# A change to a kernel

A Trainium2 kernel in raw Bass. Each change is traced through the code before it is run; then its result is given, and at the end why.

## The inputs

From the reference program:

~~~python
kernel_name = 'mk_decoder_postln_d2_seqx_r8_daa6f8'
~~~

The reference program's inputs, by name, type and shape:

~~~text
x: float32 [64, 64, 128]
ctx_1024: float32 [64, 64, 128]
mask_BxS2_bk0: bool [64, 64]
L0_attn_Wq: float32 [128, 128]
L0_attn_bq: float32 [128]
L0_attn_Wk: float32 [128, 128]
L0_attn_bk: float32 [128]
L0_attn_Wv: float32 [128, 128]
L0_attn_bv: float32 [128]
L0_attn_Wo: float32 [128, 128]
L0_attn_bo: float32 [128]
L0_attn_rel_bias: float32 [16, 257]
L0_xattn_Wq: float32 [128, 128]
L0_xattn_Wk: float32 [128, 128]
L0_xattn_Wv: float32 [128, 128]
L0_xattn_Wo: float32 [128, 128]
L0_ffn_Ws1: float32 [128, 64]
L0_ffn_Ws2: float32 [64, 128]
L0_ffn_W1: float32 [8, 128, 64]
L0_ffn_W2: float32 [8, 64, 128]
L0_ffn_Wr: float32 [128, 8]
L1_attn_proj_mat: float32 [8, 128]
L1_attn_Wq: float32 [128, 128]
L1_attn_bq: float32 [128]
L1_attn_Wk: float32 [128, 128]
L1_attn_bk: float32 [128]
L1_attn_Wv: float32 [128, 128]
L1_attn_bv: float32 [128]
L1_attn_Wo: float32 [128, 128]
L1_attn_bo: float32 [128]
L1_xattn_g1: float32 [128]
L1_xattn_b1: float32 [128]
L1_xattn_g2: float32 [128]
L1_xattn_b2: float32 [128]
L1_xattn_Wq: float32 [128, 1024]
L1_xattn_Wkv: float32 [128, 2048]
L1_xattn_Wout: float32 [1024, 128]
L1_ffn_norm1_w: float32 [128]
L1_ffn_w1: float32 [512, 128]
L1_ffn_act_scale: float32 [1]
L1_ffn_act_bias: float32 [1]
L1_ffn_norm2_w: float32 [512]
L1_ffn_w2: float32 [128, 512]
~~~

## The kernel

This version passes the check below. Parts that the changes do not touch are left out, as marked.

~~~python
from contextlib import ExitStack
import numpy as np
import concourse.bass as bass
from concourse import mybir
F32 = mybir.dt.float32
BF16 = mybir.dt.bfloat16
I32 = mybir.dt.int32
ALU = mybir.AluOpType
ACT = mybir.ActivationFunctionType
AX = mybir.AxisListType
P = 128
S = 64
B = 64
H = 16
DH = 8
NT = B * S // P
T = 4
# ... lines 18 to 22 left out
CONST = {"ident": P, "headmask": H, "cos": S, "sin": S}
# ... lines 24 to 37 left out
class Count:
    def __init__(self, i, per):
        self.i, self.per = i, per
    def __call__(self, n):
        assert 1 <= n <= self.per
        return self.i * self.per + n
# ... lines 44 to 53 left out
def residual_step(nc, c, norm, step, tile, t, branch, x):
    step(nc.vector.tensor_tensor(norm.sums[:, t, :], branch, x, ALU.add))
# ... lines 56 to 58 left out
def residual_group(nc, c, norm, step, i, branch, x):
    step(nc.vector.tensor_tensor(norm.sums[:, :, :], branch, x, ALU.add))
    for t in range(T):
        last = nc.vector.bn_stats(norm.stats[:, t, :], norm.sums[:, t, :])
# ... lines 63 to 65 left out
        last = nc.vector.bn_aggr(norm.moments[:, t, :], norm.stats[:, t, :])
# ... lines 67 to 70 left out
def attention_phase(nc, ctx, c, name, cross):
    sb = lambda n, shape, dt=F32: ctx.enter_context(nc.sbuf_tensor(f"{name}_{n}", shape, dt))
# ... lines 73 to 75 left out
    stream, moments, rstd, ps = c["stream"], c["moments"], c["rstd"], c["psum"]
    pre = "c_" if cross else "a_"
    scale = float(DH) ** -0.5
# ... lines 79 to 95 left out
    names = ("staged xT_ps xT_sb proj_ps proj_sb v_ps v_sb kx scores softening shifted exped pT_ps pT_sb pv_ps inverse "
# ... lines 97 to 99 left out
    with nc.Block() as block:
# ... lines 101 to 108 left out
        def _(pe):
            def columns_of(g):
                pe.wait_ge(s["staged"], Count(g, 1)(1))
                for t in range(T):
                    last = nc.tensor.transpose(ps[:, 0, t * P:(t + 1) * P], xs[:, t, :], k("ident"))
                last.then_inc(s["xT_ps"], 1)
# ... lines 115 to 119 left out
            def project_in(g):
                pe.wait_ge(s["xT_sb"], Count(g, 1)(1))
# ... lines 122 to 129 left out
            def values(g):
# ... lines 131 to 136 left out
                last.then_inc(s["v_ps"], 1)
            def scores(g, t):
# ... lines 139 to 142 left out
                elif t == 1:
                    pe.wait_ge(s["v_sb"], Count(g, 1)(1))
# ... lines 145 to 208 left out
        def _(act):
            def columns_of(g):
                act.wait_ge(s["xT_ps"], Count(g, 1)(1))
                nc.scalar.copy(xT[:, :], ps[:, 0, :]).then_inc(s["xT_sb"], 1)
# ... lines 213 to 215 left out
            def project_in(g):
                if not cross:
                    act.wait_ge(s["proj_ps"], Count(g, 1)(1))
                    nc.scalar.activation(KT[:, :], ps[:, 0, :], ACT.Identity, bias=w("a_bk")).then_inc(s["proj_sb"], 1)
                    nc.scalar.activation(QT[:, :], ps[:, 1, :], ACT.Identity, bias=c["bq_scaled"][:, :],
                                         scale=scale).then_inc(s["proj_sb"], 1)
            def exponent(g, t):
                act.wait_ge(s["shifted"], Count(g, T)(t + 1))
                nc.scalar.activation(prob[:, t % 2, :, :], prob[:, t % 2, :, :], ACT.Exp,
                                     scale=scale if cross else 1.0).then_inc(s["exped"], 1)
# ... lines 226 to 253 left out
        def _(dve):
            def stage(g):
                for t in range(T):
                    tile = g * T + t
                    last = nc.vector.tensor_scalar(xs[:, t, :], stream[:, bass.ds(tile, 1), :],
                                                   moments[:, bass.ds(tile, 1), 0], rstd[:, bass.ds(tile, 1)],
                                                   ALU.subtract, ALU.mult)
                last.then_inc(s["staged"], 1)
                dve.wait_ge(s["staged"], Count(g, 1)(1))
                if cross:
                    nc.vector.tensor_scalar(stream[:, bass.ds(g * T, T), :], xs[:, :, :], 1.0, None, ALU.mult)
                else:
                    nc.vector.tensor_tensor(stream[:, bass.ds(g * T, T), :], xs[:, :, :],
                                            w("a_bo").unsqueeze(1).to_broadcast([P, T, P]), ALU.add)
            def rope(g):
                dve.wait_ge(s["proj_ps"], Count(g, 1)(1))
                for n, tab in enumerate(("cos", "sin", "cos", "sin")):
# ... lines 271 to 274 left out
            def values(g):
                dve.wait_ge(s["v_ps"], Count(g, 1)(1))
                for q in range(2):
                    for par in range(2):
# ... lines 279 to 282 left out
                        else:
                            bv = w("a_bv")[par * S:(par + 1) * S, :].rearrange("p (j e d) -> p j e d", e=2, d=DH)[:, :, par, :]
                            last = nc.vector.tensor_tensor(dst, src, bv.unsqueeze(1).to_broadcast([S, 4, PAIRS, DH]), ALU.add)
                last.then_inc(s["v_sb"], 1)
            def soften(g, t):
# ... lines 288 to 292 left out
                if not cross:
                    step(nc.vector.tensor_tensor(prob[:, t % 2, :, :], sc, c["relbias"][:, :, :], ALU.add))
                    sc = prob[:, t % 2, :, :]
                step(nc.vector.tensor_reduce(top[:, t % 2, :], sc, AX.X, ALU.max))
                nc.vector.tensor_tensor(prob[:, t % 2, :, :], sc, top[:, t % 2, :].unsqueeze(2).to_broadcast([P, H, S]),
                                        ALU.subtract).then_inc(s["shifted"], 1)
# ... lines 299 to 339 left out
        def _(pool):
            def keys(g, t):
                if t == 0:
                    if cross:
                        pool.wait_ge(s["roped"], Count(g, 1)(1))
                        nc.gpsimd.tensor_tensor(KT[:, :], ropes[:, 2, :], ropes[:, 3, :], ALU.add).then_inc(s["proj_sb"], 1)
                        nc.gpsimd.tensor_tensor(QT[:, :], ropes[:, 0, :], ropes[:, 1, :], ALU.add).then_inc(s["proj_sb"], 1)
# ... lines 347 to 364 left out
def stage_tiles(nc, c, xs, i):
    for t in range(T):
        tile = i * T + t
        last = nc.vector.tensor_scalar(xs[:, t, :], c["stream"][:, bass.ds(tile, 1), :], c["moments"][:, bass.ds(tile, 1), 0],
                                       c["rstd"][:, bass.ds(tile, 1)], ALU.subtract, ALU.mult)
    return last
def experts_phase(nc, ctx, c, name):
    sb = lambda n, shape, dt=F32: ctx.enter_context(nc.sbuf_tensor(f"{name}_{n}", shape, dt))
    s = {n: c["sem"](f"{name}_{n}") for n in (
        "staged xT_ps xT_sb logits_ps pad_zero gap expgap prob up pick relu_done gated hidden down_ps down_sb y_ps "
        "steps tile_done turn_done").split()}
    w, ps = c["w"], c["psum"]
# ... lines 377 to 384 left out
    with nc.Block() as block:
        @block.tensor
        def _(pe):
            pe.wait_ge(s["pad_zero"], 1)
            with pe.Fori(0, G) as i:
                one, up, down = Count(i, 1), Count(i, C + 1), Count(i, C)
                pe.wait_ge(s["staged"], one(1))
                for t in range(T):
                    last = nc.tensor.transpose(ps[:, 0, t * P:(t + 1) * P], xs[:, t, :], c["const"]("ident"))
                last.then_inc(s["xT_ps"], 1)
                pe.wait_ge(s["xT_sb"], one(1))
# ... lines 396 to 414 left out
                raise_(1)
                pick(0)
                pick(1)
                for n in range(C + 1):
                    if n + 2 < C + 1:
                        raise_(n + 2)
                    if n + 2 < C:
                        pick(n + 2)
                    pe.wait_ge(s["hidden"], up(n + 1))
                    last = nc.tensor.matmul(ps[:, 6, :], w("e_w2")[:, n * P:(n + 1) * P], hid[:, n, :],
                                            start=(n == 0), stop=(n == C))
                last.then_inc(s["down_ps"], 1)
                pe.wait_ge(s["down_sb"], one(1))
                for t in range(T):
                    last = nc.tensor.transpose(ps[:, 7, t * P:(t + 1) * P], yT[:, t * P:(t + 1) * P], c["const"]("ident"))
                last.then_inc(s["y_ps"], 1)
                pe.wait_ge(s["turn_done"], one(1))
        @block.scalar
        def _(act):
            with act.Fori(0, G) as i:
                one, up, down = Count(i, 1), Count(i, C + 1), Count(i, C)
                act.wait_ge(s["xT_ps"], one(1))
                nc.scalar.copy(xT[:, :], ps[:, 0, :]).then_inc(s["xT_sb"], 1)
                act.wait_ge(s["gap"], one(1))
                nc.scalar.activation(gap[:, :], gap[:, :], ACT.Exp).then_inc(s["expgap"], 1)
                def relu_of(n):
                    rows = P if n < C else F
                    act.wait_ge(s["up"], up(n + 1))
                    if 2 <= n < C:
                        act.wait_ge(s["gated"], down(n - 1))
                    nc.scalar.activation(relu[0:rows, n % 2, :], ps[0:rows, 2 + n % 2, :], ACT.Relu).then_inc(s["relu_done"], 1)
                relu_of(0)
                for n in range(C + 1):
                    if n + 1 <= C:
                        if n + 1 == C:
                            act.wait_ge(s["gated"], down(C - 1))
                        relu_of(n + 1)
                    if n < C:
                        act.wait_ge(s["gated"], down(n + 1))
                        nc.scalar.activation(hid[:, n, :], gated[:, n % 2, :], ACT.Square).then_inc(s["hidden"], 1)
                    else:
                        act.wait_ge(s["relu_done"], up(C + 1))
                        nc.scalar.activation(hid[0:F, n, :], relu[0:F, n % 2, :], ACT.Square).then_inc(s["hidden"], 1)
                act.wait_ge(s["down_ps"], one(1))
                nc.scalar.copy(yT[:, :], ps[:, 6, :]).then_inc(s["down_sb"], 1)
                act.wait_ge(s["turn_done"], one(1))
        @block.vector
        def _(dve):
            nc.vector.memset(hid[:, C, :], 0.0).then_inc(s["pad_zero"], 1)
            with dve.Fori(0, G) as i:
                one, up, down = Count(i, 1), Count(i, C + 1), Count(i, C)
                step = Chain(dve, s["steps"], i, STEPS)
                stage_tiles(nc, c, xs, i).then_inc(s["staged"], 1)
                dve.wait_ge(s["logits_ps"], one(1))
                nc.vector.tensor_scalar(logits[:, :, :], ps[:, 1, 0:T * E].rearrange("p (t e) -> p t e", e=E), 1.0, None, ALU.mult)
                for t in range(T):
                    last = nc.vector.max(best[:, t, :], ps[:, 1, t * E:(t + 1) * E])
                step(last)
                nc.vector.tensor_tensor(gap[:, :], best[:, :, 1], best[:, :, 0], ALU.subtract).then_inc(s["gap"], 1)
                step(nc.vector.tensor_tensor(chosen[:, :, :], logits[:, :, :], best[:, :, 0:1].to_broadcast([P, T, E]), ALU.is_equal))
                dve.wait_ge(s["expgap"], one(1))
                step(nc.vector.tensor_scalar(gap[:, :], gap[:, :], 1.0, None, ALU.add))
                step(nc.vector.reciprocal(gap[:, :], gap[:, :]))
                step(nc.vector.tensor_scalar(gap[:, :], gap[:, :], 1.0, None, ALU.is_ge))
                nc.vector.tensor_tensor(prob[:, :, :, :], chosen[:, :, :].unsqueeze(3).to_broadcast([P, T, E, F]),
                                        gap[:, :].unsqueeze(2).unsqueeze(3).to_broadcast([P, T, E, F]), ALU.mult).then_inc(s["prob"], 1)
                for n in range(C):
                    dve.wait_ge(s["relu_done"], up(n + 1))
                    dve.wait_ge(s["pick"], down(n + 1))
                    if n >= 2:
                        dve.wait_ge(s["hidden"], up(n - 1))
                    nc.vector.tensor_tensor(gated[:, n % 2, :], ps[:, 4 + n % 2, :], relu[:, n % 2, :], ALU.mult).then_inc(s["gated"], 1)
                for t in range(T):
                    if t == 0:
                        dve.wait_ge(s["y_ps"], one(1))
                    residual_step(nc, c, norm, step, i * T + t, t, ps[:, 7, t * P:(t + 1) * P], xs[:, t, :]).then_inc(s["tile_done"], 1)
                dve.wait_ge(s["tile_done"], Count(i, T)(T))
                assert step.n == STEPS, step.n
                keep_moments(nc, c, norm, i).then_inc(s["turn_done"], 1)
                dve.wait_ge(s["turn_done"], one(1))
# ... lines 495 to 501 stand in the diff
    Q4 = H // 4
    UNIT = 1024
    KU = H * M // UNIT
    UPG = T * KU + Q4 * 2
    MAGIC = 1.5 * 2.0 ** 23
    TWO_PI, HALF_PI = 6.2831850, 1.5707962
    xs, xT, norm = sb("xs", [P, T, P]), sb("xT", [P, T * P]), Norm(sb)
# ... lines 509 to 514 stand in the diff
    kvs = sb("kvs", [P, Q4, 2, M])
    kvm = sb("kvm", [P, T, Q4, 2, P])
    oT, yT = sb("oT", [P, Q4, T * P]), sb("yT", [P, T * P])
    half_pi, qb, vb = sb("half_pi", [P, 1]), sb("qb", [P, 1]), sb("vb", [P, P])
    kb = sb("kb", [P, 1])
    turn_scale = float(DH) ** -0.5 / (2 * np.pi)
    with nc.Block() as block:
        @block.tensor
        def _(pe):
            def columns_of(g):
                pe.wait_ge(s["staged"], Count(g, 1)(1))
                for t in range(T):
                    last = nc.tensor.transpose(ps[:, 6, t * P:(t + 1) * P], xs[:, t, :], c["const"]("ident"))
                last.then_inc(s["xT_ps"], 1)
            def keys_and_values(g):
                pe.wait_ge(s["xT_sb"], Count(g, 1)(1))
                nc.tensor.matmul(ps[:, 7, :], w("f_wk"), xT[:, :], start=True, stop=True).then_inc(s["k_ps"], 1)
                for t in range(T):
                    last = nc.tensor.matmul(ps[:, 6, t * P:(t + 1) * P], xT[:, t * P:(t + 1) * P], w("f_wv"), start=True, stop=True)
                last.then_inc(s["v_ps"], 1)
            def queries(g):
                pe.wait_ge(s["k_sb"], Count(g, 1)(1))
                nc.tensor.matmul(ps[:, 7, :], w("f_wq"), xT[:, :], start=True, stop=True).then_inc(s["q_ps"], 1)
            def angles(g, n):
                unit = Count(g, UPG)
                if n == 0:
                    pe.wait_ge(s["k_sb"], Count(g, 1)(1))
                if n == T * KU:
                    pe.wait_ge(s["q_sb"], Count(g, 1)(1))
                if n >= 2:
                    pe.wait_ge(s["reduced"], unit(n - 1))
                for q in range(2):
                    out = ps[:, 2 * (n % 2) + q, :]
                    if n < T * KU:
                        t, u = divmod(n, KU)
                        h = u * 8 + q * 4
                        last = nc.tensor.matmul(out, kT[:, t * P:(t + 1) * P], projX[:, h:h + 4, :], start=True, stop=True)
# ... lines 552 to 569 stand in the diff
                    pe.wait_ge(s["kvT_sb"], Count(g, T)(t))
                for q in range(Q4):
                    for e in range(2):
                        n = 2 * q + e
                        last = nc.tensor.transpose(ps[:, 6 + n // 4, (n % 4) * P:(n % 4 + 1) * P], kvs[:, q, e, :], c["const"]("ident"))
                last.then_inc(s["kvT_ps"], 1)
            def outputs(g, q):
                pe.wait_ge(s["feats"], Count(g, UPG)(T * KU + 2 * q + 2))
                if q == 0:
                    pe.wait_ge(s["kvT_sb"], Count(g, T)(T))
                if q >= 2:
                    pe.wait_ge(s["o_sb"], Count(g, Q4)(q - 1))
                for t in range(T):
                    for e in range(2):
                        for r in range(4):
                            last = nc.tensor.matmul(ps[32 * r:32 * r + 32, 4 + q % 2, t * P:(t + 1) * P],
                                                    kvm[:, t, q, e, 32 * r:32 * r + 32], qf[:, q % 2, r, e, t * P:(t + 1) * P],
                                                    start=(e == 0), stop=(e == 1))
                last.then_inc(s["o_ps"], 1)
            def combine(g):
                for par in range(2):
                    for q in range(Q4):
                        if par == 0:
                            pe.wait_ge(s["o_sb"], Count(g, Q4)(q + 1))
                        at = (par * Q4 + q) * P
                        toks = oT[:, q, :].rearrange("p (t b s) -> p t b s", b=2, s=S)[:, :, par, :]
                        last = nc.tensor.matmul(ps[:, 6, par * 256:(par + 1) * 256], w("f_wo")[:, at:at + P], toks,
                                                start=(q == 0), stop=(q == Q4 - 1))
                last.then_inc(s["y_ps"], 1)
                pe.wait_ge(s["yT_sb"], Count(g, 1)(1))
                for t in range(T):
                    last = nc.tensor.transpose(ps[:, 7, t * P:(t + 1) * P], yT[:, t * P:(t + 1) * P], c["const"]("ident"))
                last.then_inc(s["yt_ps"], 1)
# ... lines 603 to 613 stand in the diff
                            angles(g, n)
# ... lines 615 to 620 stand in the diff
                    if ahead and q == 1:
                        keys_and_values(g + 1)
                    if ahead and q == 2:
                        queries(g + 1)
                    outputs(g, q)
                if ahead:
                    pe.wait_ge(s["v_sb"], Count(g + 1, 1)(1))
                    pe.wait_ge(s["q_sb"], Count(g + 1, 1)(1))
                combine(g)
                if ahead:
                    pe.wait_ge(s["out_read"], Count(g, 1)(1))
            pe.wait_ge(s["consts"], 6)
            columns_of(0)
            keys_and_values(0)
            queries(0)
            angles(0, 0)
            angles(0, 1)
            with pe.Fori(0, G - 1) as g:
                main(g, True)
            main(G - 1, False)
        @block.scalar
        def _(act):
            nc.scalar.mul(qb[:, :], w("f_bq"), turn_scale).then_inc(s["consts"], 1)
            nc.scalar.mul(kb[:, :], w("f_bk"), turn_scale).then_inc(s["consts"], 1)
            nc.scalar.mul(vb[:, :], w("f_bv"), 1.0 / M).then_inc(s["consts"], 1)
            act.wait_ge(s["consts"], 6)
# ... lines 647 to 652 stand in the diff
                if n < T * KU:
                    if n >= 2 and n % KU == 0:
                        act.wait_ge(s["kv_ps"], Count(g, T)(n // KU))
                    sin, cos = feats[:, n % 2, :, 1, :], feats[:, n % 2, :, 0, :]
                    view = lambda a: a.rearrange("p (h m) -> p h m", m=M)
                else:
                    v = n - T * KU
                    if v >= 4 and v % 2 == 0:
                        act.wait_ge(s["o_ps"], Count(g, Q4)(v // 2 - 1))
# ... lines 662 to 668 stand in the diff
                act.wait_ge(s["kv_ps"], Count(g, T)(t + 1))
                if t >= 1:
                    act.wait_ge(s["kvT_ps"], Count(g, T)(t))
# ... lines 672 to 677 stand in the diff
                    if ahead and n == T * KU + 1:
                        columns_of(g + 1)
                act.wait_ge(s["y_ps"], Count(g, 1)(1))
                nc.scalar.copy(yT[:, :].rearrange("p (t b s) -> p b t s", b=2, s=S),
                               ps[:, 6, :].rearrange("p (b t s) -> p b t s", b=2, s=S)).then_inc(s["yT_sb"], 1)
            columns_of(0)
            with act.Fori(0, G - 1) as g:
                main(g, True)
            main(G - 1, False)
        @block.vector
        def _(dve):
            nc.vector.memset(half_pi[:, :], HALF_PI).then_inc(s["consts"], 1)
            nc.vector.memset(vS[:, :, :, :], 0.0).then_inc(s["consts"], 1)
            dve.wait_ge(s["consts"], 6)
            def stage(g):
                stage_tiles(nc, c, xs, g).then_inc(s["staged"], 1)
                dve.wait_ge(s["staged"], Count(g, 1)(1))
                nc.vector.tensor_tensor(c["stream"][:, bass.ds(g * T, T), :], xs[:, :, :],
                                        w("f_bo").unsqueeze(1).to_broadcast([P, T, P]), ALU.add)
            def keys(g):
                dve.wait_ge(s["k_ps"], Count(g, 1)(1))
                nc.vector.tensor_scalar(kT[:, :], ps[:, 7, :], turn_scale, kb[:, :], ALU.mult, ALU.add).then_inc(s["k_sb"], 1)
            def values(g):
                dve.wait_ge(s["v_ps"], Count(g, 1)(1))
                for b in range(2):
                    half = slice(b * S, (b + 1) * S)
                    last = nc.vector.scalar_tensor_tensor(
                        vS[half, :, :, b * DH:(b + 1) * DH], ps[half, 6, :].rearrange("p (t h d) -> p t h d", h=H, d=DH), 1.0 / M,
                        vb[half, :].rearrange("p (h d) -> p h d", d=DH).unsqueeze(1).to_broadcast([S, T, H, DH]), ALU.mult, ALU.add)
                last.then_inc(s["v_sb"], 1)
            def queries(g):
# ... lines 709 to 721 stand in the diff
            def keep_kv(g, t):
                dve.wait_ge(s["kvT_ps"], Count(g, T)(t + 1))
                nc.vector.tensor_copy(kvm[:, t, :, :, :], ps[:, 6:8, :].rearrange("p a (b e m) -> p (a b) e m", b=2, e=2)).then_inc(s["kvT_sb"], 1)
            def keep_o(g, q):
                dve.wait_ge(s["o_ps"], Count(g, Q4)(q + 1))
                nc.vector.tensor_copy(oT[:, q, :], ps[:, 4 + q % 2, :]).then_inc(s["o_sb"], 1)
            def main(g, ahead):
                for n in range(2, UPG + (2 if ahead else 0)):
                    if n < UPG:
                        reduce_(g, n, Count(g, UPG)(n + 1))
                    else:
                        dve.wait_ge(s["feats"], Count(g, UPG)(n - 1))
                        reduce_(g + 1, n - UPG, Count(g + 1, UPG)(n - UPG + 1))
                    if n < T * KU and n % 2 == 1 and n >= 5:
                        keep_kv(g, (n - 5) // 2)
                    v = n - T * KU
                    if v == 0:
                        keep_kv(g, T - 2)
                        if ahead:
                            stage(g + 1)
                    if v == 2:
                        keep_kv(g, T - 1)
                    if ahead and v == 5:
                        keys(g + 1)
                        values(g + 1)
                    if v >= 4 and v % 2 == 0 and v < 8:
                        keep_o(g, v // 2 - 2)
                    if ahead and v == 7:
                        queries(g + 1)
                keep_o(g, Q4 - 2)
                keep_o(g, Q4 - 1)
                dve.wait_ge(s["yt_ps"], Count(g, 1)(1))
                residual_group(nc, c, norm, Chain(dve, s["steps"], g, 3), g, ps[:, 7, :].rearrange("p (t d) -> p t d", d=P),
                               c["stream"][:, bass.ds(g * T, T), :]).then_inc(s["out_read"], 1)
            stage(0)
            keys(0)
            values(0)
            queries(0)
            reduce_(0, 0, 1)
            reduce_(0, 1, 2)
            with dve.Fori(0, G - 1) as g:
                main(g, True)
            main(G - 1, False)
        @block.gpsimd
        def _(pool):
            nc.gpsimd.tensor_tensor(projX[:, :, :], w("f_proj").unsqueeze(1).to_broadcast([P, H, M]),
                                    c["const"]("headmask").unsqueeze(2).to_broadcast([P, H, M]), ALU.mult).then_inc(s["consts"], 1)
def latents_phase(nc, ctx, c, name):
    sb = lambda n, shape, dt=F32: ctx.enter_context(nc.sbuf_tensor(f"{name}_{n}", shape, dt))
    s = {n: c["sem"](f"{name}_{n}") for n in (
        "mats_in ab_ps ab_sb stats2 root2 ctx_in prep prep_steps consts staged scaled latT_ps latT_sb ctxT_ps XT_sb X_ps X_sb "
        "th_ps th_sb th16 rough top diag scores exped sums share px_ps px_sb recip y_ps yT_sb yt_ps steps out_read prep0 prep1 prep2 taken XT16").split()}
    w, ps = c["w"], c["psum"]
    norm = Norm(sb)
    lat, cx = sb("lat", [P, T, P]), sb("cx", [P, T, P])
    momc = sb("momc", [P, NT, 2])
    rstd2, rstdc = sb("rstd2", [P, NT]), sb("rstdc", [P, NT])
    keep, drop, bias = sb("keep", [P, NT]), sb("drop", [P, NT]), sb("bias", [P, B])
    A, N = sb("A", [P, H, P]), sb("N", [P, H, P])
    ident, ident16 = c["const"]("ident"), c["ident16"]
    ones16, ones32 = sb("ones16", [P, P], BF16), sb("ones32", [P, P])
    with ExitStack() as early:
        load = lambda n, shape, dt=F32: early.enter_context(nc.sbuf_tensor(f"{name}_{n}", shape, dt))
        mats = load("mats", [P, 4, PAIRS, P])
        cs = load("cs", [P, NT, P])
        mask = load("mask", [P, NT + B], mybir.dt.uint8)
        stats, momt = load("stats2", [P, T, 6]), load("momt", [P, T, 2])
        with nc.Block() as block:
            @block.sync
            def _(sp):
                sp.dma_start(mats[:, :, :, :], c["l_mats"]).then_inc(s["mats_in"], 16)
                sp.dma_start(mask[:, :], c["mask"]).then_inc(s["mats_in"], 16)
                sp.dma_start(cs[:, :, :], c["ctx"]).then_inc(s["ctx_in"], 16)
            @block.tensor
            def _(pe):
                pe.wait_ge(s["mats_in"], 32)
                for h in range(H):
                    if h == 8:
                        pe.wait_ge(s["ab_sb"], 4)
                    par = h % 2
# ... lines 802 to 808 left out
            def _(act):
                for q in range(2):
                    act.wait_ge(s["ab_ps"], q + 1)
                    for par in range(2):
                        heads = slice(8 * q + par, 8 * q + 8, 2)
                        nc.scalar.activation(A[:, heads, :], ps[:, par, :].rearrange("p (h d) -> p h d", d=P), ACT.Copy,
                                             scale=0.125).then_inc(s["ab_sb"], 1)
# ... lines 816 to 820 left out
            def _(dve):
# ... lines 822 to 825 left out
                nc.vector.tensor_scalar(drop[:, :], mask[:, 0:NT], -1.0, 1.0, ALU.mult, ALU.add)
                nc.vector.tensor_scalar(bias[:, :], mask[:, NT:NT + B], 1e30, 1e30, ALU.mult, ALU.subtract)
# ... lines 828 to 831 left out
                nc.vector.tensor_scalar(rstd2[:, :], rstd2[:, :], LN_EPS, None, ALU.add)
# ... lines 833 to 844 left out
                nc.vector.tensor_scalar(rstdc[:, :], momc[:, :, 1], LN_EPS, None, ALU.add).then_inc(s["stats2"], 1)
# ... lines 846 to 865 left out
    with nc.Block() as block:
# ... lines 867 to 873 left out
        def _(pe):
            def heads(g, gathered):
                one, head = Count(g, 1), Count(g, H)
                pe.wait_ge(s["staged"], one(1))
# ... lines 878 to 970 left out
        def _(act):
# ... lines 972 to 982 left out
            def main(g):
                batch = Count(g, GB)
                for b in range(GB):
# ... lines 986 to 988 left out
                    nc.scalar.activation(prob[:, b % 4, :, :], ps[:, 2:4, :], ACT.Exp,
                                         bias=bias_now[:, b:b + 1]).then_inc(s["exped"], 1)
# ... lines 991 to 1001 left out
        def _(dve):
            def prepare(g, after):
# ... lines 1004 to 1006 left out
                for t in range(T):
                    tile = g * T + t
                    nc.vector.tensor_scalar(lat[:, t, :], c["stream"][:, bass.ds(tile, 1), :], c["moments"][:, bass.ds(tile, 1), 0],
                                            rstd2[:, bass.ds(tile, 1)], ALU.subtract, ALU.mult)
                    nc.vector.tensor_scalar(xs[:, t, :], c["stream"][:, bass.ds(tile, 1), :], c["moments"][:, bass.ds(tile, 1), 0],
                                            c["rstd"][:, bass.ds(tile, 1)], ALU.subtract, ALU.mult)
                for t in range(T):
                    tile = g * T + t
                    last = nc.vector.tensor_scalar(cx[:, t, :], craw[:, t, :], momc[:, bass.ds(tile, 1), 0],
                                                   rstdc[:, bass.ds(tile, 1)], ALU.subtract, ALU.mult)
# ... lines 1017 to 1064 left out
            nc.vector.tensor_scalar(bias_now[:, :], bias[:, 0:GB], 1.0, None, ALU.mult)
            heads(0, None)
            start(0)
            with dve.Fori(0, G - 1) as g:
                main(g, True)
                dve.wait_ge(s["exped"], Count(g, GB)(GB))
                nc.vector.tensor_scalar(bias_now[:, :], bias[:, bass.ds((g + 1) * GB, GB)], 1.0, None, ALU.mult)
# ... lines 1072 to 1079 left out
        def _(pool):
            wide = lambda a: a.unsqueeze(1).to_broadcast([P, T, P])
            group = lambda a, g: a[:, bass.ds(g * T, T)].unsqueeze(2).to_broadcast([P, T, P])
            def prepare(g, part):
# ... lines 1084 to 1088 left out
                elif part == 2:
                    pool.wait_ge(s["prep0"], Count(g, 1)(1))
                    nc.gpsimd.tensor_tensor(lat[:, :, :], gx[:, 0, :, :], wide(w("l_b2")), ALU.add)
                elif part == 3:
                    nc.gpsimd.tensor_tensor(cx[:, :, :], gx[:, 1, :, :], wide(w("l_b1")), ALU.add).then_inc(s["prep1"], 1)
# ... lines 1094 to 1098 left out
                elif part == 6:
                    pool.wait_ge(s["prep2"], Count(g, 1)(1))
                    nc.gpsimd.tensor_tensor(cx[:, :, :], gx[:, 0, :, :], gx[:, 1, :, :], ALU.add).then_inc(s["staged"], 1)
# ... lines 1102 to 1135 left out
def bitlinear_phase(nc, ctx, c, name):
    sb = lambda n, shape, dt=F32: ctx.enter_context(nc.sbuf_tensor(f"{name}_{n}", shape, dt))
    s = {n: c["sem"](f"{name}_{n}") for n in (
        "mags mag_ps quant ws_ready staged ss1 root1 x_ready x_ps x_sb h_ps r_sb h_sb g_sb ss2 root2 q_ready q_ps q_sb y_ps "
        "tile_done turn_done steps wsteps taken out1").split()}
    w, ps = c["w"], c["psum"]
    HID = 512
    HC = HID // P
    MAGIC = 1.5 * 2.0 ** 23
# ... lines 1145 to 1157 left out
    def quantise(link, values, out, scales, deqs, biggest, width, weight_mean):
# ... lines 1159 to 1166 left out
        return nc.vector.tensor_scalar(out, values, MAGIC, MAGIC, ALU.add, ALU.subtract)
    with nc.Block() as block:
        def down(pe, per_tile, t):
            pe.wait_ge(s["q_sb"], per_tile(t + 1))
# ... lines 1171 to 1176 left out
        def _(pe):
# ... lines 1178 to 1180 left out
            with pe.Fori(0, G) as i:
# ... lines 1182 to 1191 left out
                for t in range(T):
                    if t >= 2:
                        pe.wait_ge(s["q_sb"], per_tile(t - 1))
# ... lines 1195 to 1197 left out
                    last.then_inc(s["q_ps"], 1)
# ... lines 1199 to 1203 left out
        def _(act):
            with act.Fori(0, G) as i:
                one, per_tile = Count(i, 1), Count(i, T)
                act.wait_ge(s["staged"], one(1))
# ... lines 1208 to 1211 left out
                nc.scalar.activation(ss1[:, :], ss1[:, :], ACT.Sqrt, bias=eps[:, :], scale=1.0 / P).then_inc(s["root1"], 1)
                act.wait_ge(s["x_ps"], one(1))
                nc.scalar.copy(xiT[:, :], ps[:, 0, :]).then_inc(s["x_sb"], 1)
                for t in range(T):
                    act.wait_ge(s["h_ps"], per_tile(t + 1))
                    nc.scalar.activation(r[:, t, :], ps[:, 1 + t, :], ACT.Relu, scale=deq[:, t:t + 1]).then_inc(s["r_sb"], 1)
# ... lines 1218 to 1226 left out
                nc.scalar.activation(ss2[:, :], ss2[:, :], ACT.Sqrt, bias=eps[:, :], scale=1.0 / HID).then_inc(s["root2"], 1)
                for t in range(T):
                    act.wait_ge(s["q_ps"], per_tile(t + 1))
                    nc.scalar.copy(hiT[:, t % 2, :], ps[:, 5 + t % 2, :]).then_inc(s["q_sb"], 1)
                act.wait_ge(s["turn_done"], one(1))
        @block.vector
        def _(dve):
# ... lines 1234 to 1236 left out
            for n in range(2):
                last = nc.vector.tensor_reduce(mags[:, n:n + 1], raw[n], AX.X, ALU.add, apply_absolute_value=True)
# ... lines 1239 to 1245 left out
            early(nc.vector.tensor_scalar(wtmp[:, :, :], wtmp[:, :, :], MAGIC, MAGIC, ALU.add, ALU.subtract))
            nc.vector.tensor_scalar(wq[:, :, :], wtmp[:, :, :], -1.0, 1.0, ALU.max, ALU.min).then_inc(s["quant"], 1)
            dve.wait_ge(s["quant"], 1)
            with dve.Fori(0, G) as i:
# ... lines 1250 to 1252 left out
                stage_tiles(nc, c, xs, i).then_inc(s["staged"], 1)
# ... lines 1254 to 1258 left out
                for t in range(T):
                    dve.wait_ge(s["h_sb"], per_tile(t + 1))
                    nc.vector.tensor_scalar(hh[:, t, :], r[:, t, :], w("b_as"), w("b_ab"), ALU.mult, ALU.add).then_inc(s["g_sb"], 1)
# ... lines 1262 to 1274 left out
def norm_phase(nc, ctx, c, name):
# ... lines 1276 to 1278 left out
    with nc.Block() as block:
        @block.vector
        def _(dve):
            nc.vector.tensor_scalar(rstd[:, :], c["moments"][:, :, 1], LN_EPS, None, ALU.add).then_inc(var_ready, 1)
# ... lines 1283 to 1288 left out
def output_phase(nc, ctx, c, out):
# ... lines 1290 to 1293 left out
    with nc.Block() as block:
        @block.vector
        def _(dve):
            with dve.Fori(0, NT) as i:
                nc.vector.tensor_scalar(y[:, bass.ds(i, 1), :], c["stream"][:, bass.ds(i, 1), :], c["moments"][:, bass.ds(i, 1), 0],
                                        c["rstd"][:, bass.ds(i, 1)], ALU.subtract, ALU.mult).then_inc(normed, 1)
# ... lines 1300 to 1305 left out
def build(nc, ins, out, upto=6, start=0):
# ... lines 1307 to 1309 left out
    with ExitStack() as ctx:
        sb = lambda n, shape, dt=F32: ctx.enter_context(nc.sbuf_tensor(n, shape, dt))
# ... lines 1312 to 1357 left out
        for n, phase in enumerate(phases[:upto]):
# ... lines 1359 to 1362 left out
            with ExitStack() as own:
                phase(own)
                norm_phase(nc, own, c, f"n{n}")
                phase_end()
        early_room.close()
        with ExitStack() as own:
            output_phase(nc, own, c, out)
def laid_out(inp):
# ... lines 1371 to 1406 left out
    t = {
        "ident": np.eye(P), "headmask": np.arange(P)[:, None] // DH == np.arange(H), "cos": np.cos(angle),
        "sin": np.where(d[:, None] < DH // 2, -np.sin(angle), np.sin(angle)),
# ... lines 1410 to 1427 left out
~~~

## The check

Each version is built for the chip and then run in the instruction-level simulator with its race detector on. The run must end, and the outputs must be finite and agree with the reference within bounds. A version can fail by a data race, a semaphore race, a deadlock, NaN or inf, wrong values, a read of memory that it has not written, or a refusal by the build. The simulator fills memory that was never written with NaN and refuses most reads of bytes that still belong to an earlier tile.

## Change 1, to the kernel above

~~~diff
--- before.py
+++ after.py
@@ -495,7 +495,7 @@
 def fourier_phase(nc, ctx, c, name):
     sb = lambda n, shape, dt=F32: ctx.enter_context(nc.sbuf_tensor(f"{name}_{n}", shape, dt))
     s = {n: c["sem"](f"{name}_{n}") for n in (
-        "consts staged xT_ps xT_sb k_ps k_sb v_ps v_sb q_ps q_sb z_ps reduced rounded wrapped feats kv_ps kv_sb kvT_ps kvT_sb o_ps o_sb "
+        "consts staged xT_ps xT_sb k_ps k_sb v_ps v_sb q_ps q_sb z_ps reduced rounded whole wrapped feats kv_ps kv_sb kvT_ps kvT_sb o_ps o_sb "
         "y_ps yT_sb yt_ps steps out_read").split()}
     w, ps = c["w"], c["psum"]
     M = 128
@@ -509,6 +509,8 @@
     qT, kT = sb("qT", [P, T * P]), sb("kT", [P, T * P])
     projX = sb("projX", [P, H, M])
     vS = sb("vS", [P, T, H, 32])
+    rounded = sb("rounded", [P, UNIT])
+    BY_SCALAR = (2, 5, 8, 10, 12, 14)
     whole, frac, wrap = sb("whole", [P, UNIT]), sb("frac", [P, 2, UNIT]), sb("wrap", [P, 2, UNIT])
     feats = sb("feats", [P, 2, 8, 2, M])
     qf = sb("qf", [P, 2, 4, 2, T * P])
@@ -552,18 +554,18 @@
                     else:
                         last = nc.tensor.matmul(out, projX[:, 2 * (n - T * KU) + q, :], qT[:, :], start=True, stop=True)
                 last.then_inc(s["z_ps"], 1)
-            def key_values(g, t):
-                if t >= 1:
+            def key_values(g, t, u):
+                if t >= 1 and u == 0:
                     pe.wait_ge(s["kv_sb"], Count(g, T)(t))
-                for u in range(KU):
-                    pe.wait_ge(s["feats"], Count(g, UPG)(t * KU + u + 1))
-                    if t == 0 and u == 0:
-                        pe.wait_ge(s["v_sb"], Count(g, 1)(1))
-                    for h in range(8 * u, 8 * u + 8):
-                        q, r = divmod(h, 4)
-                        last = nc.tensor.matmul(ps[32 * r:32 * r + 32, 4 + q // 2, (q % 2) * 256:(q % 2 + 1) * 256],
-                                                vS[:, t, h, :], feats[:, (t * KU + u) % 2, h % 8, :, :], start=True, stop=True)
-                last.then_inc(s["kv_ps"], 1)
+                pe.wait_ge(s["feats"], Count(g, UPG)(t * KU + u + 1))
+                if t == 0 and u == 0:
+                    pe.wait_ge(s["v_sb"], Count(g, 1)(1))
+                for h in range(8 * u, 8 * u + 8):
+                    q, r = divmod(h, 4)
+                    last = nc.tensor.matmul(ps[32 * r:32 * r + 32, 4 + q // 2, (q % 2) * 256:(q % 2 + 1) * 256],
+                                            vS[:, t, h, :], feats[:, (t * KU + u) % 2, h % 8, :, :], start=True, stop=True)
+                if u == KU - 1:
+                    last.then_inc(s["kv_ps"], 1)
             def turn_key_values(g, t):
                 pe.wait_ge(s["kv_sb"], Count(g, T)(t + 1))
                 if t >= 1:
@@ -603,11 +605,11 @@
             def main(g, ahead):
                 for t in range(T):
                     angles(g, 2 * t + 2)
-                    key_values(g, t)
+                    key_values(g, t, 0)
                     angles(g, 2 * t + 3)
+                    key_values(g, t, 1)
                     if t >= 1:
                         turn_key_values(g, t - 1)
-                turn_key_values(g, T - 1)
                 for q in range(Q4):
                     for n in (T * KU + 2 * q + 2, T * KU + 2 * q + 3):
                         if n < UPG:
@@ -615,6 +617,8 @@
                         elif ahead:
                             pe.wait_ge(s["reduced"], Count(g, UPG)(n - 1))
                             angles(g + 1, n - UPG)
+                    if q == 0:
+                        turn_key_values(g, T - 1)
                     if ahead and q == 0:
                         pe.wait_ge(s["kvT_sb"], Count(g, T)(T))
                         columns_of(g + 1)
@@ -647,6 +651,13 @@
             def columns_of(g):
                 act.wait_ge(s["xT_ps"], Count(g, 1)(1))
                 nc.scalar.copy(xT[:, :], ps[:, 6, :]).then_inc(s["xT_sb"], 1)
+            def round_(g, n):
+                unit = Count(g, UPG)
+                act.wait_ge(s["z_ps"], unit(n + 1))
+                if n > BY_SCALAR[0]:
+                    act.wait_ge(s["reduced"], unit(max(m for m in BY_SCALAR if m < n) + 1))
+                nc.scalar.activation(rounded[:, :], ps[:, 2 * (n % 2):2 * (n % 2) + 2, :].rearrange("p a b -> p (a b)"),
+                                     ACT.Copy, bias=MAGIC).then_inc(s["rounded"], 1)
             def features(g, n):
                 unit = Count(g, UPG)
                 act.wait_ge(s["reduced"], unit(n + 1))
@@ -662,7 +673,7 @@
                     h = (v % 2) * 2
                     sin, cos = qf[:, (v // 2) % 2, h:h + 2, 1, :], qf[:, (v // 2) % 2, h:h + 2, 0, :]
                     view = lambda a: a.rearrange("p (h m) -> p h m", h=2)
-                nc.scalar.activation(sin, view(frac[:, n % 2, :]), ACT.Sin, scale=TWO_PI)
+                nc.scalar.activation(sin, view(frac[:, n % 2, :]), ACT.Sin, scale=-TWO_PI if n in BY_SCALAR else TWO_PI)
                 act.wait_ge(s["wrapped"], unit(n + 1))
                 nc.scalar.activation(cos, view(wrap[:, n % 2, :]), ACT.Sin, bias=half_pi[:, :], scale=-TWO_PI).then_inc(s["feats"], 1)
             def keep_kv(g, t):
@@ -672,6 +683,8 @@
                 nc.scalar.copy(kvs[:, :, :, :], ps[:, 4:6, :].rearrange("p a (b e m) -> p (a b) e m", b=2, e=2)).then_inc(s["kv_sb"], 1)
             def main(g, ahead):
                 for n in range(UPG):
+                    if n + 2 in BY_SCALAR:
+                        round_(g, n + 2)
                     features(g, n)
                     if n <= T * KU and n % 2 == 0 and n >= 2:
                         keep_kv(g, n // 2 - 1)
@@ -709,13 +722,21 @@
                 dve.wait_ge(s["q_ps"], Count(g, 1)(1))
                 nc.vector.tensor_scalar(qT[:, :], ps[:, 7, :], turn_scale, qb[:, :], ALU.mult, ALU.add).then_inc(s["q_sb"], 1)
             def reduce_(g, n, unit):
-                dve.wait_ge(s["z_ps"], unit)
                 z = ps[:, 2 * (n % 2):2 * (n % 2) + 2, :].rearrange("p a b -> p (a b)")
-                nc.vector.tensor_scalar(whole[:, :], z, MAGIC, MAGIC, ALU.add, ALU.subtract).then_inc(s["rounded"], 1)
-                dve.wait_ge(s["rounded"], unit)
+                if n in BY_SCALAR:
+                    dve.wait_ge(s["rounded"], Count(g, len(BY_SCALAR))(BY_SCALAR.index(n) + 1))
+                else:
+                    dve.wait_ge(s["z_ps"], unit)
+                    own = Count(g, UPG - len(BY_SCALAR))(n + 1 - sum(m < n for m in BY_SCALAR))
+                    nc.vector.tensor_scalar(whole[:, :], z, MAGIC, MAGIC, ALU.add, ALU.subtract).then_inc(s["whole"], 1)
+                    dve.wait_ge(s["whole"], own)
                 if n >= 2:
                     dve.wait_ge(s["feats"], Count(g, UPG)(n - 1))
-                nc.vector.tensor_tensor(frac[:, n % 2, :], z, whole[:, :], ALU.subtract).then_inc(s["reduced"], 1)
+                if n in BY_SCALAR:
+                    nc.vector.scalar_tensor_tensor(frac[:, n % 2, :], rounded[:, :], MAGIC, z, ALU.subtract, ALU.subtract
+                                                   ).then_inc(s["reduced"], 1)
+                else:
+                    nc.vector.tensor_tensor(frac[:, n % 2, :], z, whole[:, :], ALU.subtract).then_inc(s["reduced"], 1)
                 dve.wait_ge(s["reduced"], unit)
                 nc.vector.tensor_scalar(wrap[:, n % 2, :].bitcast(I32), frac[:, n % 2, :].bitcast(I32), 0x7FFFFFFF, None,
                                         ALU.bitwise_and).then_inc(s["wrapped"], 1)
~~~

### Trace

**Step 1, hunks in order.**
- Semaphore list: adds `whole`. `rounded` keeps its name.
- Buffers: a [P, 1024] fp32 SBUF tensor `rounded` (4 KiB per partition) and the tuple `BY_SCALAR = (2, 5, 8, 10, 12, 14)`.
- PE `key_values(g, t, u)` does one unit per call. It touches banks 4 and 5, `kv_sb`, `feats`, `v_sb` and `kv_ps`.
- PE `main`: `angles(2t+3)` is between the two halves. `turn_key_values(g, T - 1)` moves into the q loop at q == 0 (banks 6 and 7).
- ACT gets `round_`: it reads z banks 0-1 or 2-3, writes `rounded`, and waits on `z_ps` and `reduced`.
- ACT `features`: the sine scale is negated for the tuple's units.
- ACT `main`: `round_(g, n + 2)` is issued before `features(g, n)`.
- DVE `reduce_`: two paths, with semaphores `rounded` (by ACT) and `whole` (by DVE).

**Step 2, constants.** M=128, KU=16*128/1024=2, UPG=8+8=16, and G is presumably 32/4=8. The tuple has 6 members, so 10 units stay on DVE.

**Step 3, counts of the new semaphores.** `own` is n+1 minus the number of members below n. For n=0,1,3,4,6,7,9,11,13,15 it gives 1,2,3,4,5,6,7,8,9,10, exactly the increments per group. Units 0 and 1 of group g+1 run at the end of `main(g)` as `reduce_(g + 1, ...)`, so they wait for (g+1)*10+1 and +2, following the tenth. `rounded` gets 6 increments per group from ACT in the order 2,5,8,10,12,14, and DVE waits for indices 1..6 in that order. Each semaphore has one incrementing engine, so no wait can be met by another's increment.

**Step 4, arithmetic.** ACT writes fl(z + MAGIC), the ScalarE page's single-rounding affine, so `rounded` holds MAGIC + round(z). DVE computes (rounded - MAGIC) - z = round(z) - z, the negative of the usual fraction. The sine takes `scale=-TWO_PI`, restoring the sign. The cosine uses `wrap`, which has the sign bit cleared by 0x7FFFFFFF, so it does not depend on sign. The range stays within half a turn. Values agree for both kinds of unit, and in `features(g, n)` n is always the unit's own number.

**Step 5, operand legality.** `scalar_tensor_tensor` has `rounded` in SBUF and z in PSUM: one PSUM tensor input, both from partition 0. Its argument order matches the one in `values`. The ACT Copy reads two fp32 banks into SBUF with an immediate bias. Copy with an immediate scale already stands in the latents phase; the affine with bias is what the ScalarE page gives for an ACTIVATE, adding a constant included. Does the tensor's name clash with the semaphore's? Latents already has a semaphore and a tensor both called `stats2` under one prefix.

**Step 6, lifetime of `rounded`.** For n=5 ACT waits `reduced` unit(3), which is unit 2's read. n=8 waits unit(6), n=10 unit(9), n=12 unit(11), n=14 unit(13). For n=2 no such wait exists: can it overwrite unit 14's value of the previous group? ACT first ran `features(g-1, 15)`, which waits `reduced` for unit 15, and DVE's unit 14 read is behind an earlier value of the same semaphore. The wrap-around is ordered. DVE never reads before the write, by `dve.wait_ge(s["rounded"], ...)`.

**Step 7, z banks.** PE refills unit n's banks for n+2 only after `reduced` of n. For a member, that increment follows DVE's wait on `rounded`, so ACT's read is complete too. ACT and DVE on the same bank: in a member unit DVE reads z only after ACT has finished. DVE's previous read of that bank pair, unit n-2, ended before PE wrote z(n). DVE dropped its own `z_ps` wait there, but ACT's wait precedes `rounded`. No PSUM collision arises here.

**Step 8, ACT ahead of PE: is there a cycle?** `round_(n+2)` blocks ACT before features(n), so PE must reach angles(n+2) with only features up to n-1.
- n=0, z2: angles(2) opens `main` and needs reduced(0).
- n=3, z5: ahead of it are key_values(0,1) (features 1), key_values(1,0) (features 2, kv_sb 1 from ACT's keep_kv(0) at n=2). Unit 3 needs features 1.
- n=6, z8: key_values(2,1) needs features 5. turn(1) needs kv_sb 2 (ACT n=4) and kvT_sb 1, DVE after unit 5, whose rounding ACT issued at n=3. Unit 6 needs features 4.
- n=8, z10: key_values(3,1) needs features 7. turn(2) needs kv_sb 3 (ACT n=6) and kvT_sb 2 (DVE n=7). Unit 8 needs rounded(8), issued at n=6, and features 6. With turn(3) still before angles(10) PE would need kv_sb 4, which ACT makes only after features(8). The moved call removes that cycle.

**Step 9, the rest of the group.** After z10, angles(11) needs reduced(9); DVE before it does keep_kv(2), fed by turn(2), already issued. Then turn(3) takes kv_sb 4 from ACT at n=8 and kvT_sb 3. `columns_of(g+1)` needs kvT_sb 4 from DVE at v==2, after unit 10, whose rounding preceded features(8). ACT's wait for xT_ps at n=9 is therefore met.
- n=10, z12: outputs(0) needs features 9; unit 10 needs features 8.
- n=12, z14: keys_and_values(g+1) has xT_sb; outputs(1) needs features 11; unit 12 needs rounded(12) and features 10.
Units 0 and 1 of the next group wait for reduced 14 and 15, with z14 rounded at ACT n=12. The last group follows the same order without the lookahead. No cycle.

**Step 10, split key_values and moved transposes.** u=0 writes bank 4 and u=1 bank 5. The kv_sb wait at u=0 comes first on the same queue, so it covers both. `kv_ps` rises only after u=1, once per t, and ACT waits for it before features 2, 4, 6 overwrite the feature slots. turn(3) still precedes `outputs(g, 0)`, so banks 4 and 5 are free through kv_sb 4. It precedes `columns_of(g+1)` behind kvT_sb 4 on bank 6, and in the last group outputs(0) waits for kvT_sb 4 before `combine` touches bank 6.

**Step 11, `frac`, `wrap`, `whole`.** The wait on `feats` n-1 remains before either write of `frac`. Each `whole` write follows DVE's wait on the previous `reduced`, so its earlier read is complete.

**Step 12, space.** The phase's printed tensors come to roughly 113 KiB with `rounded`. Shared weights are in lines left out, so the total cannot be formed; growth is 4 KiB.

**Step 13, weighing.** No fault was met. The riskiest new access is ACT's write of `rounded` for unit 2 without its own wait, closed by `act.wait_ge(s["reduced"], unit(n + 1))` at n=15. The tightest wait is z10 on ACT, closed by the moved `turn_key_values`. Residual risk lies in the unseen space total and in Copy's bias handling. The forecast is a pass.

Verdict before the run: it passes the check (chance of passing: 88 in 100).

### Result

The version passed the check.

## Why change 1 passed

A near version deadlocked:

~~~text
DeadlockException: Deadlock detected!
simulate(): machine quiescent with 5 timeline(s) still parked — deadlock:
  Core 0: ACT waits for PE, PE waits for ACT.
  The program has branches, so an instruction said to be still to come may never run.
  Core 0: ACT is stuck at I-2954 (EventSemaphore, just before kernel.py:658): f_z_ps (Sem111) is 10 and must be >= 11. PE I-2171 (Matmult, kernel.py:553) adds 1 on each pass of its loop, and PE is stuck in that loop at I-2326; 29 more instructions would add to it.
[cut]
~~~

From that version to this one:

~~~diff
--- before.py
+++ after.py
@@ -611,5 +611,4 @@
                     if t >= 1:
                         turn_key_values(g, t - 1)
-                turn_key_values(g, T - 1)
                 for q in range(Q4):
                     for n in (T * KU + 2 * q + 2, T * KU + 2 * q + 3):
@@ -619,4 +618,6 @@
                             pe.wait_ge(s["reduced"], Count(g, UPG)(n - 1))
                             angles(g + 1, n - UPG)
+                    if q == 0:
+                        turn_key_values(g, T - 1)
                     if ahead and q == 0:
                         pe.wait_ge(s["kvT_sb"], Count(g, T)(T))
~~~

The tight place is ACT's order. For n = 8 it runs `round_(g, n + 2)`, so it waits for z of unit 10 before `features(g, 8)` and before the fourth `keep_kv`, which alone brings `kv_sb` to 4. PE must therefore issue `angles(g, 10)` without needing that count.

In this version it can. Before `angles(g, 10)`, PE needs `feats` 8, `kv_sb` 3 and `kvT_sb` 2, and `reduced` for unit 8, whose rounding ACT issued at n = 6. `turn_key_values(g, T - 1)` comes after `angles` 10 and 11, under `if q == 0:`.

The near version had that call before the q loop. Its first line is `pe.wait_ge(s["kv_sb"], Count(g, T)(t + 1))`, that is 4. PE waited for ACT's fourth copy, and ACT waited for unit 10. The message shows ACT stuck with `f_z_ps` at 10 needing 11, which is `unit(n + 1)` for n = 10 in group 0. It does not name PE's semaphore in the printed part; `kv_sb` is the likely one.

The deciding rule comes from the code: each engine meets its waits in program order. The move stays safe because the call still precedes `outputs(g, 0)`, which writes bank 4, and `columns_of(g + 1)`, which uses bank 6 and which PE reaches only after its wait for `kvT_sb` 4. The chip is not run.

The trace in hindsight. The forecast was right, for the real cause. Step 8 decided it: it traced z10 and stated that with the transposes "still before angles(10) PE would need kv_sb 4", the cycle that the near run's message fits.

Step 12 is false: "roughly 113 KiB with `rounded`". The phase's printed tensors add up to 129,548 bytes, about 126.5 KiB per partition, before `Norm`. Its growth figure of 4 KiB is right.

Step 2's G of 8 is a presumption, since its definition is left out; no count depends on it. The pass settles two open doubts for the checker: the space total fits, and the ACT Copy with `bias=MAGIC` builds and gives acceptable values.

To carry over. When an engine's work is issued ahead of its older steps, list for each such early wait everything the producing engine must pass first, and check that none of it needs a step now queued behind that wait.
